# A change to a kernel

A Trainium2 kernel in raw Bass. Each change is traced through the code before it is run; then its result is given, and at the end why.

## The inputs

From the reference program:

~~~python
kernel_name = 'mk_recurrent_d2_jaxref_r4_41cfc6'
~~~

The reference program's inputs, by name, type and shape:

~~~text
L0_attn_x: float32 [4, 1024, 256]
L0_attn_qkv_w: float32 [256, 768]
L0_attn_qkv_b: float32 [768]
L0_attn_proj_w: float32 [256, 256]
L0_attn_proj_b: float32 [256]
L0_attn_rel_bias: float32 [127, 16]
L0_ffn_w_router: float32 [256, 32]
L0_ffn_w_gate: float32 [32, 256, 256]
L0_ffn_w_up: float32 [32, 256, 256]
L0_ffn_w_down: float32 [32, 256, 256]
L1_attn_Wq: float32 [256, 256]
L1_attn_bq: float32 [256]
L1_attn_Wk: float32 [256, 256]
L1_attn_bk: float32 [256]
L1_attn_Wv: float32 [256, 256]
L1_attn_bv: float32 [256]
L1_ffn_Wg: float32 [256, 8]
L1_ffn_bg: float32 [8]
L1_ffn_W1: float32 [8, 256, 1024]
L1_ffn_b1: float32 [8, 1024]
L1_ffn_W2: float32 [8, 1024, 256]
L1_ffn_b2: float32 [8, 256]
~~~

## The kernel

This version passes the check below. Parts that the changes do not touch are left out, as marked.

~~~python
import numpy as np
import concourse.bass as bass
from concourse import mybir
F32 = mybir.dt.float32
I32 = mybir.dt.int32
ALU = mybir.AluOpType
ACT = mybir.ActivationFunctionType
AX = mybir.AxisListType
P = 128
BATCH, SEQ, D = 4, 1024, 256
T = BATCH * SEQ
NT = T // P
KD = D // P
LN_EPS = 1e-5
HEADS, WIN = 16, 64
HD = D // HEADS
PAIRS = HEADS // 2
E0, F0 = 32, 256
CAP = -(-5 * T // (4 * E0))
SLOTS0 = E0 * CAP
E1, F1, TOPK = 8, 1024, 2
PAIR_SLOTS, SINGLE_SLOTS, PAIRS_BEFORE = T * TOPK // (2 * P), E1, 18
SLOT_TILES = [2] * PAIRS_BEFORE + [1] * SINGLE_SLOTS + [2] * (PAIR_SLOTS - PAIRS_BEFORE)
SLOT_AT = [*range(0, 2 * PAIRS_BEFORE, 2), *range(2 * PAIR_SLOTS, 2 * PAIR_SLOTS + SINGLE_SLOTS),
           *range(2 * PAIRS_BEFORE, 2 * PAIR_SLOTS, 2)]
NSLOT = len(SLOT_TILES)
TILES1 = sum(SLOT_TILES)
SLOTS1 = TILES1 * P
assert PAIRS_BEFORE % 2 == 0 and (T * TOPK + E1 * (P - 1)) // P <= TILES1
KF1, WEXP = F1 // P, KD * F1 + F1 // P * D + F1 // P + D
UNIT_EPS, TOPK_EPS = 1e-8, 1e-8
CONST_COLS = {}
def constants():
    p = np.arange(P)
    parts = [
# ... lines 36 to 40 left out
        ("iota0", np.tile(np.arange(E0), (P, 1))),
        ("iota0_low", np.tile(np.arange(E0) - E0, (P, 1))),
        ("iota1_low", np.tile(np.arange(E1) - E1, (P, 1))),
        ("token", (np.arange(NT) * P)[None, :] + p[:, None] + 1),
        ("row_no", np.tile(np.arange(P), (P, 1))),
        ("row_aside", T + 1 + np.arange(TILES1)[None, :] % 2 * P + p[:, None]),
        ("slot_start", np.tile(np.array(SLOT_AT) * P, (P, 1))),
    ]
    at = 0
# ... lines 50 to 63 left out
CONSTS = constants()
class Waits:
    def __init__(self, engine):
        self.engine, self.seen = engine, {}
    def wait_ge(self, sem, value):
        if self.seen.get(sem, 0) < value:
            self.engine.wait_ge(sem, value)
            self.seen[sem] = value
class Count:
    def __init__(self):
        self.n = 0
    def step(self):
        self.n += 1
        return 1
class Use:
    def __init__(self, bank, before, filled, emptied):
        self.bank, self.before, self.filled, self.emptied = bank, before, filled, emptied
class Banks:
    def __init__(self):
        self.fills, self.frees, self.use = [0] * 8, [0] * 8, {}
    def take(self, item, bank, frees=1):
        before = self.frees[bank]
        self.fills[bank] += 1
        self.frees[bank] += frees
        self.use[item] = Use(bank, before, self.fills[bank], self.frees[bank])
GT = 4 * CAP // P
GROUP = 4
UNITS, UW, UT, SR, PR0, STEPS = NT // 2, 4, 2 * P, 2, 3, 2 * NT
FIRST_TILES = 7
RR, TILES0, ROWS_AT_ONCE = 4, SLOTS0 // P, 8
FIRST_EXPERT_STEP = 8
POOL_STEPS = [*range(9), *range(50, STEPS)]
QUARTERS = NT // 4
def schedule0(banks):
    plan, turns = [], {"misc": 0, "gu": 0}
    def bank_of(kind):
        turns[kind] += 1
        return {"misc": (2, 3), "gu": (4, 5)}[kind][turns[kind] % 2]
    def add(what, *at):
        item = (what, *at)
        plan.append(item)
        if what in ("q", "v", "pturn", "oturn", "proj", "rows", "down"):
            banks.take(item, bank_of("misc"))
        elif what == "k":
            banks.take(item, bank_of("misc"), 2)
        elif what == "gu":
            banks.take(item, bank_of("gu"))
        elif what == "score":
            banks.take(item, at[0] % 2)
        elif what == "pv":
            banks.take((*item, 0), 6)
            banks.take((*item, 1), 7)
        elif what == "turn":
            layer, g = at
            for t in range(g, g + 8, 2):
                banks.take(("turn", layer, t // 2), (4, 5)[(t // 2) % 2])
        elif what == "logits0" and at[0] in (8, 24):
            banks.take(("logits0", at[0] // 16), 6 + at[0] // 16)
        elif what == "route0_count":
            for i in range(2):
                banks.take(("before0", i), 4 + i)
                banks.take(("total0", i), 6 + i)
        elif what == "route0_sum":
            banks.take(item, 4)
        elif what == "fold":
            for n in range(3):
                for c in range(KD):
                    banks.take(("wf", n, c), c)
            banks.take(("bf",), 2)
        elif what == "route1":
            banks.take(item, 4)
    def routing():
        for what in ("best", "hot", "count", "put", "rows", "sum", "known", "get", "gate"):
            add(f"route0_{what}")
            yield
# ... lines 139 to 191 left out
    def advance(generator, n=1):
        return [next(generator, generator) for _ in range(n)][-1] is generator
    route, ffn, combine = routing(), experts(), combination()
    def turned(g):
        add("turn", 0, g)
        add("logits0", g)
# ... lines 198 to 230 left out
    for _ in combine:
        pass
    return plan
CH = 2 * P
CHUNKS, PER_BATCH = T // CH, SEQ // CH
QQ, KK, VV = 0, 1, 2
HR, FIRST_H_BANK = 3, 2
WR = 3
XR = 3
YR = 6
ROW_GROUPS = [(k, t) for t in range(0, NT, ROWS_AT_ONCE) for k in range(TOPK)]
DX = D + E1
XS_AT = PAIRS_BEFORE + SINGLE_SLOTS
IN_ORDER = NSLOT - 8
PASS_AT_ONCE = 2
STORE_AT = IN_ORDER + QUARTERS // PASS_AT_ONCE + 1
FR, SR1, PR1 = 6, 3, 3
NO_ROW = 2 * T
def schedule1(banks):
    plan, turns = [], {"spectra": 0}
    def add(what, *at):
        item = (what, *at)
        plan.append(item)
        if what == "spectra":
            for n in (KK, VV, QQ):
                turns["spectra"] += 1
                banks.take(("spectra", at[0], n), turns["spectra"] % 2)
        elif what == "nyq_count":
            banks.take(("nyq_upto",), 2)
            banks.take(("nyq_total",), 3)
        elif what == "route1_count":
            banks.take(("before1",), 4)
            banks.take(("total1",), 5)
        elif what == "nyq_turn":
            banks.take(item, 6)
        elif what in ("rows_of", "inverse"):
            banks.take(item, 7)
        elif what == "xg_turn":
            banks.take(item, 6)
        elif what == "w1":
            if at[0] == 0:
                for c in range(HR):
                    banks.take((*item, c), FIRST_H_BANK + c)
        elif what == "w2":
            banks.take(item, 5)
# ... lines 276 to 286 left out
    for n in range(WR):
        add("load_weights", n)
    add("rows_of")
    for n in range(2):
        add("load_rows1", n)
    add("nyq_turn")
    add("spectra", 2)
    add("bind", 0)
    add("magnitudes", 1)
    add("route1_rest")
    add("xg_turn", 0)
    unstored = list(range(IN_ORDER, NSLOT))
    for n in range(NSLOT):
        ch = n + 1
        if n + 2 < NSLOT:
            add("load_rows1", n + 2)
        if n >= IN_ORDER:
            for q in range(QUARTERS)[PASS_AT_ONCE * (n - IN_ORDER):][:PASS_AT_ONCE]:
                add("load_pass", q)
        add("w1", n)
        if n + 1 < NSLOT:
            add("xg_turn", n + 1)
        passing = range(QUARTERS)[PASS_AT_ONCE * (n - 1 - IN_ORDER):][:PASS_AT_ONCE] if n > IN_ORDER else ()
        if n > IN_ORDER:
            add("final", n - 1)
        for q in passing:
            add("pass", q)
        if ch + 2 < CHUNKS:
            add("spectra", ch + 2)
        if ch < CHUNKS:
# ... lines 317 to 319 left out
            add("magnitudes", ch + 1)
        if ch - 1 < CHUNKS:
            add("inverse", ch - 1)
        for q in passing:
            add("store_pass", q)
        add("y1_out", n)
        if IN_ORDER <= n + 1 < NSLOT:
            add("load_sums", n + 1)
        if n + WR < NSLOT:
            add("load_weights", n + WR)
        if XS_AT <= n < XS_AT + QUARTERS:
            add("load_xs", n - XS_AT)
        if n >= STORE_AT:
            for _ in range(2):
                add("store_final", unstored.pop(0))
    for n in unstored[:-1]:
        add("store_final", n)
    add("final", NSLOT - 1)
    add("store_final", NSLOT - 1)
    add("last")
    return plan
def build(nc, a, out):
    top, SBUF_END = [16512], 229344
    def place(name, shape, dtype=F32):
        size = 4
        for n in shape[1:]:
            size *= n
        t = nc.alloc_sbuf_tensor_at(name, list(shape), dtype, offset=top[0])
        top[0] += -(-size // 32) * 32
        assert top[0] <= SBUF_END, (name, top[0])
        return t
    def dram(name, shape):
        return nc.dram_tensor(name, shape, F32, kind="Internal").ap()
    signal = nc.alloc_semaphore
    PS = nc.alloc_psum_tensor("PS", [P, 8, 512], F32)
# ... lines 355 to 359 left out
    free = [signal(f"bank{b}_free") for b in range(8)]
    xn0_dram, result0 = dram("xn0_dram", (T, D)), dram("result0", (SLOTS0, D))
    xn0_view = xn0_dram.rearrange("(t p) d -> p t d", p=P)
    xn_dram, sums = dram("xn_dram", (T, DX)), dram("sums", (T + 2 * P, D))
    wf_dram = dram("wf_dram", (P, 3 * KD * (D + 1)))
    xs_dram = dram("xs_dram", (T, 2 * D))
    x_view = a["x"].rearrange("(t p) d -> p t d", p=P)
    xs_view = xs_dram.rearrange("(t p) (h d) -> p h t d", p=P, h=2)
    x1_view = xs_view[:, 0, :, :]
    xn_view = xn_dram.rearrange("(t p) d -> p t d", p=P)
    out_view = out.rearrange("(t p) d -> p t d", p=P)
    sums_view = sums[0:T, :].rearrange("(t p) d -> p t d", p=P)
    const = place("const", [P, CONSTS[0].shape[1]])
    C = {n: const[:, lo:hi] for n, (lo, hi) in CONST_COLS.items()}
    ident = C["ident"]
# ... lines 375 to 377 left out
    token_of = place("token_of", [P, TILES1], I32)
    sum_to = place("sum_to", [P, TILES1], I32)
# ... lines 380 to 385 left out
    NB = D + 1
    RN = E1 + 3
# ... lines 388 to 394 left out
    X = place("X", [P, NT, D])
    xn_base = top[0]
    XN = place("XN", [P, NT, D])
    after_xn = top[0]
    XT = place("XT", [P, NT // 2, KD, 2 * P])
    s_base = top[0]
    S = place("S", [P, NT, D])
# ... lines 402 to 429 left out
    KB = place("KB", [P, KD, UW, 4, WIN])
    VW = 2 * HD + 1
    VB = place("VB", [P, 2, 2, PAIRS, 2, VW])
# ... lines 433 to 436 left out
    PT = place("PT", [P, 2, KD, 4, P])
    after_pt = top[0]
    inv_sum = place("inv_sum", [P, KD, 4, 2])
    O = place("O", [P, 2, PAIRS, HD])
    OT = place("OT", [P, 2, P])
# ... lines 442 to 487 left out
    slot_f = place("slot_f", [P, TOPK, NT])
    slot1 = place("slot1", [P, TOPK, NT], I32)
    weight1 = place("weight1", [P, TOPK, NT])
    number1 = place("number1", [P, TOPK, NT])
    turn_of = tmp1[:, 0:2 * TOPK * NT // E1, :].rearrange("p (a k n) e -> p a k (n e)", a=2, k=TOPK)
    weight_of = place("weight_of", [P, 2, NT, E1])
    tile_i = place("tile_i", [P, TOPK, NT], I32)
    tile_f = place("tile_f", [P, TOPK, NT])
    in_tile = place("in_tile", [P, TOPK, NT])
# ... lines 497 to 501 left out
    row_token = place("row_token", [P, TILES1])
# ... lines 503 to 515 left out
    Z = place("Z", [P, 3, 3, 2, CH])
    SQ = place("SQ", [P, 2, 3, 2, CH])
    MAG = place("MAG", [P, 3, 3, CH])
    PR = place("PR", [P, 2, 4, CH])
    RUN = place("RUN", [P, 2, 2, CH])
    U = place("U", [P, 2, 2, CH])
    s1 = place("s1", [P, 2, 2, D])
    KF = KF1
    top[0] = persistent_top
    WE = place("WE", [P, WR, WEXP])
# ... lines 526 to 528 left out
    b1 = [WE[:, i, KD * F1 + KF * D:KD * F1 + KF * D + KF] for i in range(WR)]
    b2 = [WE[:, i, WEXP - D:WEXP] for i in range(WR)]
    top[0] = persistent_top + -(-4 * WR * WEXP // 32) * 32
    xg = place("xg", [P, XR, 2, DX])
    xgT = place("xgT", [P, 2, KD, 2 * P])
    chosen = place("chosen", [P, NSLOT, E1])
    part_w = place("part_w", [P, 2, 2, E1])
    slot_w = place("slot_w", [P, 2, 2])
    assert top[0] <= after_xn
    top[0] = s_base
    hT = place("hT", [P, 2, KF, 2 * P])
    y1 = place("y1", [P, YR, 2, D])
    so_far = place("so_far", [P, 2, 2, D])
    assert top[0] <= work
    top[0] = after_xn
    xs = [place(f"xs{q}", [P, 2, 4, D]) for q in range(QUARTERS // 2)]
    assert top[0] <= s_base
    top[0] = work
    xs += [place(f"xs{q}", [P, 2, 4, D]) for q in range(QUARTERS // 2, QUARTERS)]
    sums_of = place("sums_of", [P, PR1, 4, D])
    gate_of = place("gate_of", [P, 4, D])
    xs_of = place("xs_of", [P, SR1, 2, 2 * D])
    fin = place("fin", [P, FR, 2, D])
    const_in = signal("const_in")
    x_in = [signal(f"x{q}_in") for q in range(QUARTERS)]
# ... lines 554 to 560 left out
    route, count_ready, reset_ready = signal("route"), signal("count_ready"), signal("reset_ready")
# ... lines 562 to 579 left out
    x1_saved, xn_saved = signal("x1_saved"), signal("xn_saved")
    def wait_layer0_end(w):
        u = use["proj", NT - 1]
        w.wait_ge(free[u.bank], u.emptied)
        for i in range(2):
            w.wait_ge(y0_out[i], 16 * E0)
# ... lines 586 to 589 left out
    centered1, exp1_ready, hot1_ready, slot1_ready = signal("centered1"), signal("exp1_ready"), signal("hot1_ready"), signal("slot1_ready")
# ... lines 591 to 595 left out
    rows_cut, hot_tile_found, hot_tile_ready = signal("rows_cut"), signal("hot_tile_found"), signal("hot_tile_ready")
    hot_row_ready, hot_used = signal("hot_row_ready"), signal("hot_used")
    row_step, rows_ready, number_step = signal("row_step"), signal("rows_ready"), signal("number_step")
    we_in = [signal(f"weights{i}_in") for i in range(WR)]
    xg_in = [signal(f"xg{i}_in") for i in range(XR)]
    y1_out = signal("y1_out")
    sums_zeroed, weights_saved = signal("sums_zeroed"), signal("weights_saved")
    weight_step, chosen_ready, slot_w_step, y_biased, y_summed = (signal("weight_step"), signal("chosen_ready"),
                                                                  signal("slot_w_step"), signal("y_biased"), signal("y_summed"))
    so_far_in = [signal(f"so_far{i}_in") for i in range(2)]
    gated_pass, gate_step, pass_ready, pass_stored = (signal("gated_pass"), signal("gate_step"), signal("pass_ready"),
                                                      signal("pass_stored"))
    xs_of_in = [signal(f"xs_of{i}_in") for i in range(SR1)]
    gated_fin, fin_step, fin_ready = signal("gated_fin"), signal("fin_step"), signal("fin_ready")
    stored = [signal(f"stored{i}") for i in range(2)]
    def wait_x_free(w):
        w.wait_ge(x1_saved, 16 * QUARTERS)
        w.wait_ge(xn_saved, 16 * (NT // 8))
        last = use["turn", 1, NT // 2 - 1]
        w.wait_ge(full[last.bank], last.filled)
    def wait_rows_known(w):
        w.wait_ge(rows_ready, 3)
        w.wait_ge(weights_saved, 16)
        w.wait_ge(chosen_ready, 1)
    def wait_attn1_end(w):
        for i in range(2):
            w.wait_ge(s1_saved[i], 16 * (CHUNKS // 2))
        w.wait_ge(ran, 2 * CHUNKS)
        w.wait_ge(summed, 2 * CHUNKS)
    def wait_sums(w, n):
        w.wait_ge(y1_out, 16 * sum(SLOT_TILES[:n + 1]))
    def tensor(e):
        w = Waits(e)
        def fill_from(u):
            w.wait_ge(free[u.bank], u.before)
        def emptied(item):
            w.wait_ge(free[use[item].bank], use[item].emptied)
        def turn(layer, g):
            w.wait_ge(const_in, 16)
            for pair in range(g // 2, g // 2 + 4):
                u = use["turn", layer, pair]
                fill_from(u)
                out_v = PS[:, u.bank, :].rearrange("p (k n) -> p k n", k=KD)
                for k in range(KD):
                    for j in range(2):
                        w.wait_ge(ln_xn, NT * layer + 2 * pair + j + 1)
                        m = e.transpose(out_v[:, k, j * P:(j + 1) * P], XN[:, 2 * pair + j, k * P:(k + 1) * P], ident)
                m.then_inc(full[u.bank], 1)
# ... lines 644 to 819 left out
        for what, *at in plan1:
# ... lines 821 to 875 left out
            elif what == "xg_turn":
# ... lines 877 to 880 left out
                out_v = PS[:, u.bank, :].rearrange("p (k n) -> p k n", k=KD)
                for j in range(SLOT_TILES[n]):
                    for k in range(KD):
                        m = e.transpose(out_v[:, k, j * P:(j + 1) * P], xg[:, n % XR, j, k * P:(k + 1) * P], ident)
                m.then_inc(full[u.bank], 1)
            elif what == "w1":
                n, = at
# ... lines 888 to 910 left out
    def vector(e):
        w = Waits(e)
        step, nyq_n, inv_n, bind_n = Count(), Count(), Count(), Count()
        def filled_by(u):
            w.wait_ge(full[u.bank], u.filled)
# ... lines 916 to 941 left out
        def over_experts(v, n_e):
            return v.unsqueeze(2).to_broadcast([P, NT, n_e])
        def over_tiles(v, n_e):
            return v.unsqueeze(1).to_broadcast([P, NT, n_e])
        def routed():
            w.wait_ge(route, step.n)
        def first_best(scores, best, iota_low, n_e, tmp, hot, first):
            routed()
            e.tensor_tensor(tmp, scores, over_experts(best, n_e), ALU.is_equal).then_inc(route, step.step())
            routed()
            e.scalar_tensor_tensor(out=tmp, in0=tmp, scalar=-float(n_e), in1=over_tiles(iota_low, n_e), op0=ALU.mult,
                                   op1=ALU.add).then_inc(route, step.step())
            routed()
            e.tensor_reduce(first, tmp, AX.X, ALU.min).then_inc(route, step.step())
            routed()
            e.tensor_scalar(first, first, float(n_e), None, ALU.add).then_inc(route, step.step())
            routed()
            return e.tensor_tensor(hot, over_tiles(iota_low, n_e), over_experts(first, n_e), ALU.is_equal)
        def make_reset(reset):
            e.memset(reset, 1.0).then_inc(route, step.step())
            routed()
            e.memset(reset[:, :, 0:1], 0.0).then_inc(reset_ready, 1)
# ... lines 964 to 986 left out
        for what, *at in plan0:
# ... lines 988 to 1151 left out
            elif what == "proj":
                t, = at
                u = use["proj", t]
                filled_by(u)
                w.wait_ge(sums_zeroed, 16)
                if t >= FIRST_TILES:
                    w.wait_ge(gate_ready, 1)
                    w.wait_ge(rows0_known, 1)
# ... lines 1160 to 1199 left out
        def nyq_done():
            w.wait_ge(nyq_step, nyq_n.n)
        def inv_done():
            w.wait_ge(inv_step, inv_n.n)
        for what, *at in plan1:
# ... lines 1205 to 1274 left out
            elif what == "route1_slots":
# ... lines 1276 to 1319 left out
                    e.tensor_reduce(slot_f[:, k, :], tmp1[:, :, :], AX.X, ALU.add).then_inc(route, step.step())
                routed()
                e.tensor_copy(slot1[:, :, :], slot_f[:, :, :]).then_inc(slot1_ready, 1)
                for i, (least, shift) in enumerate(((PAIRS_BEFORE * 2 * P, SINGLE_SLOTS * P),
                                                    (PAIR_SLOTS * 2 * P, -(PAIR_SLOTS - PAIRS_BEFORE) * 2 * P - SINGLE_SLOTS * P))):
                    e.tensor_scalar(turn_of[:, i, :, :], slot_f[:, :, :], float(least), float(shift), ALU.is_ge,
                                    ALU.mult).then_inc(number_step, 1)
                w.wait_ge(number_step, 2)
                e.tensor_tensor(turn_of[:, 0, :, :], turn_of[:, 0, :, :], turn_of[:, 1, :, :], ALU.add).then_inc(number_step, 1)
                w.wait_ge(number_step, 3)
                e.tensor_tensor(turn_of[:, 0, :, :], turn_of[:, 0, :, :], slot_f[:, :, :], ALU.add).then_inc(number_step, 1)
                w.wait_ge(number_step, 4)
                for k in range(TOPK):
                    e.tensor_tensor(number1[:, k, :], turn_of[:, 0, k, :], turn_of[:, 0, 1 - k, :], ALU.is_gt).then_inc(
                        number_step, 1)
                w.wait_ge(slot1_ready, 1)
                e.tensor_scalar(tile_i[:, :, :], slot1[:, :, :], P.bit_length() - 1, None, ALU.logical_shift_right).then_inc(
                    route, step.step())
                routed()
                e.tensor_copy(tile_f[:, :, :], tile_i[:, :, :]).then_inc(route, step.step())
                routed()
                e.scalar_tensor_tensor(out=in_tile[:, :, :], in0=tile_f[:, :, :], scalar=-float(P), in1=slot_f[:, :, :],
                                       op0=ALU.mult, op1=ALU.add).then_inc(rows_cut, 1)
                w.wait_ge(number_step, 4 + TOPK)
                e.scalar_tensor_tensor(out=number1[:, :, :], in0=number1[:, :, :], scalar=float(T),
                                       in1=C["token"].unsqueeze(1).to_broadcast([P, TOPK, NT]), op0=ALU.mult,
                                       op1=ALU.add).then_inc(rows_cut, 1)
# ... lines 1347 to 1370 left out
            elif what == "rows_of":
# ... lines 1372 to 1396 left out
                e.tensor_tensor(row_empty[:, :], row_empty[:, :], C["row_aside"], ALU.mult).then_inc(row_step, 1)
                e.tensor_scalar(row_later[:, :], row_later[:, :], -float(NO_ROW), float(NO_ROW), ALU.mult,
                                ALU.add).then_inc(row_step, 1)
                e.tensor_scalar(row_v[:, :], row_token[:, :], 0.0, None, ALU.max).then_inc(row_step, 1)
                w.wait_ge(row_step, 7)
                e.tensor_copy(token_of[:, :], row_v[:, :]).then_inc(rows_ready, 1)
                e.tensor_tensor(row_to[:, 0, :], row_empty[:, :], row_token[:, :], ALU.add).then_inc(row_step, 1)
                e.tensor_tensor(row_to[:, 1, :], row_later[:, :], row_v[:, :], ALU.add).then_inc(row_step, 1)
                w.wait_ge(row_step, 9)
                e.tensor_copy(sum_to[:, :], row_to[:, 0, :]).then_inc(rows_ready, 1)
                e.tensor_copy(out_to[:, :], row_to[:, 1, :]).then_inc(rows_ready, 1)
            elif what == "route1_weights":
# ... lines 1409 to 1475 left out
            elif what == "w2":
# ... lines 1477 to 1479 left out
                w.wait_ge(chosen_ready, 1)
                if n >= 2:
                    w.wait_ge(y_summed, sum(SLOT_TILES[:n - 1]))
                e.tensor_tensor(part_w[:, i, 0:tiles, :], xg[:, n % XR, 0:tiles, D:DX],
                                chosen[:, n, :].unsqueeze(1).to_broadcast([P, tiles, E1]), ALU.mult).then_inc(slot_w_step, 1)
                w.wait_ge(slot_w_step, 2 * n + 1)
                e.tensor_reduce(slot_w[:, i, 0:tiles], part_w[:, i, 0:tiles, :], AX.X, ALU.add).then_inc(slot_w_step, 1)
# ... lines 1487 to 1497 left out
                for j in range(tiles):
                    if n < IN_ORDER:
                        e.tensor_scalar(y1[:, n % YR, j, :], y1[:, n % YR, j, :], slot_w[:, i, j:j + 1], None,
                                        ALU.mult).then_inc(y_summed, 1)
                    else:
                        w.wait_ge(so_far_in[i], 16 * sum(SLOT_TILES[IN_ORDER + (n - IN_ORDER) % 2:n + 1:2]))
                        e.scalar_tensor_tensor(out=y1[:, n % YR, j, :], in0=y1[:, n % YR, j, :],
                                               scalar=slot_w[:, i, j:j + 1], in1=so_far[:, i, j, :], op0=ALU.mult,
                                               op1=ALU.add).then_inc(y_summed, 1)
            elif what == "pass":
                q, = at
# ... lines 1509 to 1531 left out
    def scalar(e):
        w = Waits(e)
        def filled_by(u):
            w.wait_ge(full[u.bank], u.filled)
# ... lines 1536 to 1673 left out
        for what, *at in plan1:
# ... lines 1675 to 1738 left out
            elif what == "final":
                n, = at
                i, nth = n % FR, n - IN_ORDER
                w.wait_ge(y_summed, sum(SLOT_TILES[:n + 1]))
                if n - FR >= IN_ORDER:
                    w.wait_ge(stored[n % 2], 16 * sum(SLOT_TILES[IN_ORDER + n % 2:n - FR + 1:2]))
                e.activation(fin[:, i, 0:SLOT_TILES[n], :], y1[:, n % YR, 0:SLOT_TILES[n], :], ACT.Tanh, bias=0.0,
                             scale=0.5).then_inc(gated_fin, 1)
    def gpsimd(e):
        w = Waits(e)
        def load_rows0(n):
            w.wait_ge(rows0_known, 1)
            w.wait_ge(xn0_saved, 16 * (NT // 8))
            w.wait_ge(ln_xn, NT)
            if n >= RR:
                u = use["rows", n - RR]
                w.wait_ge(full[u.bank], u.filled)
            e.indirect_dma_start(
                out=rows0[:, n % RR, :], out_offset=None, in_=xn0_dram,
                in_offset=bass.IndirectOffsetOnAxis(ap=token0_of[:, n:n + 1], axis=0), bounds_check=T - 1,
                oob_is_err=False).then_inc(rows_in[n % RR], 16)
        e.memset(S[:, 0, :], 0.0).then_inc(filled, 1)
        w.wait_ge(filled, 1)
        w.wait_ge(x_in[-1], 16)
        e.dma_start(sums.rearrange("(p r) d -> p r d", p=P),
                    S[:, 0:1, :].to_broadcast([P, NT + 2, D])).then_inc(sums_zeroed, 16)
        e.memset(KB[:, :, :, :, :], 0.0).then_inc(filled, 1)
        e.memset(VB[:, :, :, :, :, :], 0.0).then_inc(filled, 1)
        w.wait_ge(filled, 3)
# ... lines 1768 to 1813 left out
        for what, *at in plan1:
# ... lines 1815 to 1831 left out
            elif what == "load_rows1":
                n, = at
                w.wait_ge(rows_ready, 1)
                if n < XR:
                    wait_x_free(w)
                    w.wait_ge(weights_saved, 16)
                else:
                    last = use["xg_turn", n - XR]
                    w.wait_ge(full[last.bank], last.filled)
                    w.wait_ge(slot_w_step, 2 * (n - XR) + 1)
                for j in range(SLOT_TILES[n]):
                    tile = SLOT_AT[n] + j
                    e.indirect_dma_start(
                        out=xg[:, n % XR, j, :], out_offset=None, in_=xn_dram,
                        in_offset=bass.IndirectOffsetOnAxis(ap=token_of[:, tile:tile + 1], axis=0), bounds_check=T - 1,
                        oob_is_err=False).then_inc(xg_in[n % XR], 16)
            elif what == "y1_out":
                n, = at
                w.wait_ge(rows_ready, 3)
                w.wait_ge(y_summed, sum(SLOT_TILES[:n + 1]))
                if n == 0:
                    w.wait_ge(sums_zeroed, 16)
                elif n < IN_ORDER:
                    wait_sums(w, n - 1)
                else:
                    for q in range(min(PASS_AT_ONCE * (n + 1 - IN_ORDER), QUARTERS)):
                        w.wait_ge(x_in[q], 80)
                for j in range(SLOT_TILES[n]):
                    tile = SLOT_AT[n] + j
                    e.indirect_dma_start(
                        out=sums, out_offset=bass.IndirectOffsetOnAxis(ap=sum_to[:, tile:tile + 1], axis=0),
                        in_=y1[:, n % YR, j, :], in_offset=None, bounds_check=T + 2 * P - 1, oob_is_err=True,
                        compute_op=ALU.add if n < IN_ORDER else ALU.bypass).then_inc(y1_out, 16)
            elif what == "load_sums":
                n, = at
                w.wait_ge(rows_ready, 1)
                wait_sums(w, n - 1)
                w.wait_ge(y_summed, sum(SLOT_TILES[:n - 1]))
                for j in range(SLOT_TILES[n]):
                    tile = SLOT_AT[n] + j
                    e.indirect_dma_start(
                        out=so_far[:, n % 2, j, :], out_offset=None, in_=sums[0:T, :],
                        in_offset=bass.IndirectOffsetOnAxis(ap=token_of[:, tile:tile + 1], axis=0), bounds_check=T - 1,
                        oob_is_err=False).then_inc(so_far_in[n % 2], 16)
                if n >= IN_ORDER:
                    r = n % SR1
                    wait_attn1_end(w)
                    w.wait_ge(x1_saved, 16 * QUARTERS)
                    if n - SR1 >= IN_ORDER:
                        w.wait_ge(fin_ready, n - SR1 - IN_ORDER + 1)
                    for j in range(SLOT_TILES[n]):
                        tile = SLOT_AT[n] + j
                        e.indirect_dma_start(
                            out=xs_of[:, r, j, :], out_offset=None, in_=xs_dram,
                            in_offset=bass.IndirectOffsetOnAxis(ap=token_of[:, tile:tile + 1], axis=0), bounds_check=T - 1,
                            oob_is_err=False).then_inc(xs_of_in[r], 16)
            elif what == "store_final":
                n, = at
                i = n % FR
# ... lines 1891 to 1893 left out
                for j in range(SLOT_TILES[n]):
                    tile = SLOT_AT[n] + j
                    e.indirect_dma_start(
                        out=out, out_offset=bass.IndirectOffsetOnAxis(ap=out_to[:, tile:tile + 1], axis=0),
                        in_=fin[:, i, j, :], in_offset=None, bounds_check=T - 1, oob_is_err=False).then_inc(stored[n % 2], 16)
            elif what == "last":
                for i in range(2):
                    w.wait_ge(stored[i], 16 * sum(SLOT_TILES[IN_ORDER + i::2]))
    def sync(e):
        w = Waits(e)
        def load_gate_up(ex):
            if ex >= 2:
                u = use["gu", ex - 2, 1]
                w.wait_ge(full[u.bank], u.filled)
            for n, name in enumerate(("w_gate", "w_up")):
                e.dma_start(wgt0[:, ex % 2, n, :, :], a[name][ex].rearrange("(k p) n -> p k n", p=P)).then_inc(gu_in[ex % 2], 16)
        def load_down(ex):
            if ex >= 2:
                u = use["down", ex - 2]
                w.wait_ge(full[u.bank], u.filled)
            e.dma_start(wgt0[:, ex % 2, 2, :, :], a["w_down"][ex].rearrange("(k p) n -> p k n", p=P)).then_inc(dn_in[ex % 2], 16)
# ... lines 1915 to 1960 left out
                q, = at
                w.wait_ge(x1_ready, q + 1)
                e.dma_start(x1_view[:, 4 * q:4 * q + 4, :], X[:, 4 * q:4 * q + 4, :]).then_inc(x1_saved, 16)
        def load_xs(q):
            four = slice(4 * q, 4 * q + 4)
            for half in range(2):
                e.dma_start(xs[q][:, half, :, :], xs_view[:, half, four, :]).then_inc(x_in[q], 16)
        for what, *at in plan1:
            if what == "layer1_first":
                u = use["v", UNITS - 1]
# ... lines 1971 to 2024 left out
def kernel(**inputs):
# ... lines 2026 to 2051 left out
    for name, v in data.items():
        arrays[f"in_{name}"] = np.ascontiguousarray(v)
        a[name] = nc.dram_tensor(f"in_{name}", v.shape, mybir.dt.from_np(v.dtype), kind="ExternalInput").ap()
    out = nc.dram_tensor("out", (T, D), F32, kind="ExternalOutput").ap()
# ... lines 2056 to 2059 left out
~~~

## The check

Each version is built for the chip and then run in the instruction-level simulator with its race detector on. The run must end, and the outputs must be finite and agree with the reference within bounds. A version can fail by a data race, a semaphore race, a deadlock, NaN or inf, wrong values, a read of memory that it has not written, or a refusal by the build. The simulator fills memory that was never written with NaN and refuses most reads of bytes that still belong to an earlier tile. The race detector takes semaphore waits and drains, with what follows from them, as order. Queue order serves between TensorE's matmuls and transposes, except in the row-tile case below; on another engine it does not order a compute instruction's write after an earlier compute instruction's read, whatever the distance. It also counts as data races, when nothing orders them, two engines on one PSUM bank and 32-partition quadrant, reads included; two matmuls from different row tiles of one tiling mode into one bank and quadrant; and two Pool instructions in which different Q7 cores both read or both write the same 16 partitions, the cores being counted from each operand's start partition. A wait on an engine's compute instruction covers its earlier compute instructions. Most reads of SBUF or PSUM bytes last written under another tensor's name are refused, padding included.

## Change 1, to the kernel above

~~~diff
--- before.py
+++ after.py
@@ -20,9 +20,10 @@
 SLOTS0 = E0 * CAP
 E1, F1, TOPK = 8, 1024, 2
 PAIR_SLOTS, SINGLE_SLOTS, PAIRS_BEFORE = T * TOPK // (2 * P), E1, 18
-SLOT_TILES = [2] * PAIRS_BEFORE + [1] * SINGLE_SLOTS + [2] * (PAIR_SLOTS - PAIRS_BEFORE)
-SLOT_AT = [*range(0, 2 * PAIRS_BEFORE, 2), *range(2 * PAIR_SLOTS, 2 * PAIR_SLOTS + SINGLE_SLOTS),
-           *range(2 * PAIRS_BEFORE, 2 * PAIR_SLOTS, 2)]
+MIXED = range(PAIRS_BEFORE, PAIRS_BEFORE + SINGLE_SLOTS)
+SLOT_TILES = [2] * PAIRS_BEFORE + [1, 2] * SINGLE_SLOTS + [2] * (PAIR_SLOTS - MIXED.stop)
+SLOT_AT = [*range(0, 2 * MIXED.start, 2), *[at for n in MIXED for at in (2 * PAIR_SLOTS + n - MIXED.start, 2 * n)],
+           *range(2 * MIXED.stop, 2 * PAIR_SLOTS, 2)]
 NSLOT = len(SLOT_TILES)
 TILES1 = sum(SLOT_TILES)
 SLOTS1 = TILES1 * P
@@ -43,7 +44,7 @@
         ("iota1_low", np.tile(np.arange(E1) - E1, (P, 1))),
         ("token", (np.arange(NT) * P)[None, :] + p[:, None] + 1),
         ("row_no", np.tile(np.arange(P), (P, 1))),
-        ("row_aside", T + 1 + np.arange(TILES1)[None, :] % 2 * P + p[:, None]),
+        ("row_aside", 3 * T + 1 + np.arange(TILES1)[None, :] % 2 * P + p[:, None]),
         ("slot_start", np.tile(np.array(SLOT_AT) * P, (P, 1))),
     ]
     at = 0
@@ -236,15 +237,14 @@
 QQ, KK, VV = 0, 1, 2
 HR, FIRST_H_BANK = 3, 2
 WR = 3
-XR = 3
+XR = 4
 YR = 6
 ROW_GROUPS = [(k, t) for t in range(0, NT, ROWS_AT_ONCE) for k in range(TOPK)]
 DX = D + E1
-XS_AT = PAIRS_BEFORE + SINGLE_SLOTS
-IN_ORDER = NSLOT - 8
+XS_AT = PAIRS_BEFORE
+IN_ORDER = NSLOT - 6
 PASS_AT_ONCE = 2
-STORE_AT = IN_ORDER + QUARTERS // PASS_AT_ONCE + 1
-FR, SR1, PR1 = 6, 3, 3
+FR, SR1, PR1 = 5, 2, 3
 NO_ROW = 2 * T
 def schedule1(banks):
     plan, turns = [], {"spectra": 0}
@@ -287,7 +287,7 @@
     for n in range(WR):
         add("load_weights", n)
     add("rows_of")
-    for n in range(2):
+    for n in range(XR - 1):
         add("load_rows1", n)
     add("nyq_turn")
     add("spectra", 2)
@@ -295,22 +295,21 @@
     add("magnitudes", 1)
     add("route1_rest")
     add("xg_turn", 0)
-    unstored = list(range(IN_ORDER, NSLOT))
+    def passes(n):
+        return range(QUARTERS)[PASS_AT_ONCE * (n - IN_ORDER):][:PASS_AT_ONCE] if n >= IN_ORDER else ()
     for n in range(NSLOT):
         ch = n + 1
-        if n + 2 < NSLOT:
-            add("load_rows1", n + 2)
-        if n >= IN_ORDER:
-            for q in range(QUARTERS)[PASS_AT_ONCE * (n - IN_ORDER):][:PASS_AT_ONCE]:
-                add("load_pass", q)
+        if n + XR - 1 < NSLOT:
+            add("load_rows1", n + XR - 1)
+        for q in passes(n):
+            add("load_pass", q)
+        for q in passes(n - 1):
+            add("pass", q)
         add("w1", n)
         if n + 1 < NSLOT:
             add("xg_turn", n + 1)
-        passing = range(QUARTERS)[PASS_AT_ONCE * (n - 1 - IN_ORDER):][:PASS_AT_ONCE] if n > IN_ORDER else ()
         if n > IN_ORDER:
             add("final", n - 1)
-        for q in passing:
-            add("pass", q)
         if ch + 2 < CHUNKS:
             add("spectra", ch + 2)
         if ch < CHUNKS:
@@ -320,19 +319,17 @@
             add("magnitudes", ch + 1)
         if ch - 1 < CHUNKS:
             add("inverse", ch - 1)
-        for q in passing:
-            add("store_pass", q)
-        add("y1_out", n)
+        if n + 1 < NSLOT:
+            add("y1_out", n)
         if IN_ORDER <= n + 1 < NSLOT:
             add("load_sums", n + 1)
+        for q in passes(n - 1):
+            add("store_pass", q)
         if n + WR < NSLOT:
             add("load_weights", n + WR)
-        if XS_AT <= n < XS_AT + QUARTERS:
-            add("load_xs", n - XS_AT)
-        if n >= STORE_AT:
-            for _ in range(2):
-                add("store_final", unstored.pop(0))
-    for n in unstored[:-1]:
+        if XS_AT <= n < XS_AT + 2 * QUARTERS and n < IN_ORDER:
+            add("load_xs", *divmod(n - XS_AT, 2))
+    for n in range(IN_ORDER, NSLOT - 1):
         add("store_final", n)
     add("final", NSLOT - 1)
     add("store_final", NSLOT - 1)
@@ -360,15 +357,15 @@
     free = [signal(f"bank{b}_free") for b in range(8)]
     xn0_dram, result0 = dram("xn0_dram", (T, D)), dram("result0", (SLOTS0, D))
     xn0_view = xn0_dram.rearrange("(t p) d -> p t d", p=P)
-    xn_dram, sums = dram("xn_dram", (T, DX)), dram("sums", (T + 2 * P, D))
+    xn_dram, table = dram("xn_dram", (T, DX)), dram("table", (3 * T + 2 * P, D))
     wf_dram = dram("wf_dram", (P, 3 * KD * (D + 1)))
-    xs_dram = dram("xs_dram", (T, 2 * D))
+    of_token = table[0:3 * T, :].rearrange("(t h) d -> t (h d)", h=3)
     x_view = a["x"].rearrange("(t p) d -> p t d", p=P)
-    xs_view = xs_dram.rearrange("(t p) (h d) -> p h t d", p=P, h=2)
+    xs_view = table[0:3 * T, :].rearrange("(t p h) d -> p h t d", p=P, h=3)
     x1_view = xs_view[:, 0, :, :]
     xn_view = xn_dram.rearrange("(t p) d -> p t d", p=P)
     out_view = out.rearrange("(t p) d -> p t d", p=P)
-    sums_view = sums[0:T, :].rearrange("(t p) d -> p t d", p=P)
+    sums_view = xs_view[:, 2, :, :]
     const = place("const", [P, CONSTS[0].shape[1]])
     C = {n: const[:, lo:hi] for n, (lo, hi) in CONST_COLS.items()}
     ident = C["ident"]
@@ -529,7 +526,7 @@
     b1 = [WE[:, i, KD * F1 + KF * D:KD * F1 + KF * D + KF] for i in range(WR)]
     b2 = [WE[:, i, WEXP - D:WEXP] for i in range(WR)]
     top[0] = persistent_top + -(-4 * WR * WEXP // 32) * 32
-    xg = place("xg", [P, XR, 2, DX])
+    xg = [place(f"xg{i}", [P, 2, DX]) for i in range(XR - 1)]
     xgT = place("xgT", [P, 2, KD, 2 * P])
     chosen = place("chosen", [P, NSLOT, E1])
     part_w = place("part_w", [P, 2, 2, E1])
@@ -538,7 +535,7 @@
     top[0] = s_base
     hT = place("hT", [P, 2, KF, 2 * P])
     y1 = place("y1", [P, YR, 2, D])
-    so_far = place("so_far", [P, 2, 2, D])
+    xg.append(place(f"xg{XR - 1}", [P, 2, DX]))
     assert top[0] <= work
     top[0] = after_xn
     xs = [place(f"xs{q}", [P, 2, 4, D]) for q in range(QUARTERS // 2)]
@@ -547,7 +544,7 @@
     xs += [place(f"xs{q}", [P, 2, 4, D]) for q in range(QUARTERS // 2, QUARTERS)]
     sums_of = place("sums_of", [P, PR1, 4, D])
     gate_of = place("gate_of", [P, 4, D])
-    xs_of = place("xs_of", [P, SR1, 2, 2 * D])
+    xs_of = place("xs_of", [P, SR1, 2, 3 * D])
     fin = place("fin", [P, FR, 2, D])
     const_in = signal("const_in")
     x_in = [signal(f"x{q}_in") for q in range(QUARTERS)]
@@ -602,12 +599,11 @@
     sums_zeroed, weights_saved = signal("sums_zeroed"), signal("weights_saved")
     weight_step, chosen_ready, slot_w_step, y_biased, y_summed = (signal("weight_step"), signal("chosen_ready"),
                                                                   signal("slot_w_step"), signal("y_biased"), signal("y_summed"))
-    so_far_in = [signal(f"so_far{i}_in") for i in range(2)]
     gated_pass, gate_step, pass_ready, pass_stored = (signal("gated_pass"), signal("gate_step"), signal("pass_ready"),
                                                       signal("pass_stored"))
     xs_of_in = [signal(f"xs_of{i}_in") for i in range(SR1)]
     gated_fin, fin_step, fin_ready = signal("gated_fin"), signal("fin_step"), signal("fin_ready")
-    stored = [signal(f"stored{i}") for i in range(2)]
+    stored = [signal(f"stored{i}") for i in range(FR)]
     def wait_x_free(w):
         w.wait_ge(x1_saved, 16 * QUARTERS)
         w.wait_ge(xn_saved, 16 * (NT // 8))
@@ -881,7 +877,7 @@
                 out_v = PS[:, u.bank, :].rearrange("p (k n) -> p k n", k=KD)
                 for j in range(SLOT_TILES[n]):
                     for k in range(KD):
-                        m = e.transpose(out_v[:, k, j * P:(j + 1) * P], xg[:, n % XR, j, k * P:(k + 1) * P], ident)
+                        m = e.transpose(out_v[:, k, j * P:(j + 1) * P], xg[n % XR][:, j, k * P:(k + 1) * P], ident)
                 m.then_inc(full[u.bank], 1)
             elif what == "w1":
                 n, = at
@@ -1153,7 +1149,7 @@
                 t, = at
                 u = use["proj", t]
                 filled_by(u)
-                w.wait_ge(sums_zeroed, 16)
+                w.wait_ge(sums_zeroed, 32)
                 if t >= FIRST_TILES:
                     w.wait_ge(gate_ready, 1)
                     w.wait_ge(rows0_known, 1)
@@ -1320,27 +1316,26 @@
                     e.tensor_reduce(slot_f[:, k, :], tmp1[:, :, :], AX.X, ALU.add).then_inc(route, step.step())
                 routed()
                 e.tensor_copy(slot1[:, :, :], slot_f[:, :, :]).then_inc(slot1_ready, 1)
-                for i, (least, shift) in enumerate(((PAIRS_BEFORE * 2 * P, SINGLE_SLOTS * P),
-                                                    (PAIR_SLOTS * 2 * P, -(PAIR_SLOTS - PAIRS_BEFORE) * 2 * P - SINGLE_SLOTS * P))):
-                    e.tensor_scalar(turn_of[:, i, :, :], slot_f[:, :, :], float(least), float(shift), ALU.is_ge,
-                                    ALU.mult).then_inc(number_step, 1)
+                w.wait_ge(slot1_ready, 1)
+                e.tensor_scalar(tile_i[:, :, :], slot1[:, :, :], P.bit_length() - 1, None, ALU.logical_shift_right).then_inc(
+                    route, step.step())
+                routed()
+                e.tensor_copy(tile_f[:, :, :], tile_i[:, :, :]).then_inc(route, step.step())
+                routed()
+                e.scalar_tensor_tensor(out=in_tile[:, :, :], in0=tile_f[:, :, :], scalar=-float(P), in1=slot_f[:, :, :],
+                                       op0=ALU.mult, op1=ALU.add).then_inc(rows_cut, 1)
+                last_pair, aside = 2 * PAIR_SLOTS, 2 * MIXED.start - 0.5 - 2 * 2 * PAIR_SLOTS
+                e.tensor_scalar(turn_of[:, 1, :, :], tile_f[:, :, :], float(last_pair), None, ALU.is_ge).then_inc(number_step, 1)
+                w.wait_ge(number_step, 1)
+                e.scalar_tensor_tensor(out=turn_of[:, 0, :, :], in0=tile_f[:, :, :], scalar=aside, in1=turn_of[:, 1, :, :],
+                                       op0=ALU.add, op1=ALU.mult).then_inc(number_step, 1)
                 w.wait_ge(number_step, 2)
-                e.tensor_tensor(turn_of[:, 0, :, :], turn_of[:, 0, :, :], turn_of[:, 1, :, :], ALU.add).then_inc(number_step, 1)
+                e.tensor_tensor(turn_of[:, 0, :, :], turn_of[:, 0, :, :], tile_f[:, :, :], ALU.add).then_inc(number_step, 1)
                 w.wait_ge(number_step, 3)
-                e.tensor_tensor(turn_of[:, 0, :, :], turn_of[:, 0, :, :], slot_f[:, :, :], ALU.add).then_inc(number_step, 1)
-                w.wait_ge(number_step, 4)
                 for k in range(TOPK):
                     e.tensor_tensor(number1[:, k, :], turn_of[:, 0, k, :], turn_of[:, 0, 1 - k, :], ALU.is_gt).then_inc(
                         number_step, 1)
-                w.wait_ge(slot1_ready, 1)
-                e.tensor_scalar(tile_i[:, :, :], slot1[:, :, :], P.bit_length() - 1, None, ALU.logical_shift_right).then_inc(
-                    route, step.step())
-                routed()
-                e.tensor_copy(tile_f[:, :, :], tile_i[:, :, :]).then_inc(route, step.step())
-                routed()
-                e.scalar_tensor_tensor(out=in_tile[:, :, :], in0=tile_f[:, :, :], scalar=-float(P), in1=slot_f[:, :, :],
-                                       op0=ALU.mult, op1=ALU.add).then_inc(rows_cut, 1)
-                w.wait_ge(number_step, 4 + TOPK)
+                w.wait_ge(number_step, 3 + TOPK)
                 e.scalar_tensor_tensor(out=number1[:, :, :], in0=number1[:, :, :], scalar=float(T),
                                        in1=C["token"].unsqueeze(1).to_broadcast([P, TOPK, NT]), op0=ALU.mult,
                                        op1=ALU.add).then_inc(rows_cut, 1)
@@ -1398,11 +1393,12 @@
                 e.tensor_scalar(row_later[:, :], row_later[:, :], -float(NO_ROW), float(NO_ROW), ALU.mult,
                                 ALU.add).then_inc(row_step, 1)
                 e.tensor_scalar(row_v[:, :], row_token[:, :], 0.0, None, ALU.max).then_inc(row_step, 1)
-                w.wait_ge(row_step, 7)
+                e.tensor_scalar(row_token[:, :], row_token[:, :], 3.0, 2.0, ALU.mult, ALU.add).then_inc(row_step, 1)
+                w.wait_ge(row_step, 8)
                 e.tensor_copy(token_of[:, :], row_v[:, :]).then_inc(rows_ready, 1)
                 e.tensor_tensor(row_to[:, 0, :], row_empty[:, :], row_token[:, :], ALU.add).then_inc(row_step, 1)
                 e.tensor_tensor(row_to[:, 1, :], row_later[:, :], row_v[:, :], ALU.add).then_inc(row_step, 1)
-                w.wait_ge(row_step, 9)
+                w.wait_ge(row_step, 10)
                 e.tensor_copy(sum_to[:, :], row_to[:, 0, :]).then_inc(rows_ready, 1)
                 e.tensor_copy(out_to[:, :], row_to[:, 1, :]).then_inc(rows_ready, 1)
             elif what == "route1_weights":
@@ -1480,7 +1476,7 @@
                 w.wait_ge(chosen_ready, 1)
                 if n >= 2:
                     w.wait_ge(y_summed, sum(SLOT_TILES[:n - 1]))
-                e.tensor_tensor(part_w[:, i, 0:tiles, :], xg[:, n % XR, 0:tiles, D:DX],
+                e.tensor_tensor(part_w[:, i, 0:tiles, :], xg[n % XR][:, 0:tiles, D:DX],
                                 chosen[:, n, :].unsqueeze(1).to_broadcast([P, tiles, E1]), ALU.mult).then_inc(slot_w_step, 1)
                 w.wait_ge(slot_w_step, 2 * n + 1)
                 e.tensor_reduce(slot_w[:, i, 0:tiles], part_w[:, i, 0:tiles, :], AX.X, ALU.add).then_inc(slot_w_step, 1)
@@ -1500,9 +1496,9 @@
                         e.tensor_scalar(y1[:, n % YR, j, :], y1[:, n % YR, j, :], slot_w[:, i, j:j + 1], None,
                                         ALU.mult).then_inc(y_summed, 1)
                     else:
-                        w.wait_ge(so_far_in[i], 16 * sum(SLOT_TILES[IN_ORDER + (n - IN_ORDER) % 2:n + 1:2]))
+                        w.wait_ge(xs_of_in[i], 16 * sum(SLOT_TILES[IN_ORDER + (n - IN_ORDER) % SR1:n + 1:SR1]))
                         e.scalar_tensor_tensor(out=y1[:, n % YR, j, :], in0=y1[:, n % YR, j, :],
-                                               scalar=slot_w[:, i, j:j + 1], in1=so_far[:, i, j, :], op0=ALU.mult,
+                                               scalar=slot_w[:, i, j:j + 1], in1=xs_of[:, i, j, 2 * D:3 * D], op0=ALU.mult,
                                                op1=ALU.add).then_inc(y_summed, 1)
             elif what == "pass":
                 q, = at
@@ -1741,7 +1737,7 @@
                 i, nth = n % FR, n - IN_ORDER
                 w.wait_ge(y_summed, sum(SLOT_TILES[:n + 1]))
                 if n - FR >= IN_ORDER:
-                    w.wait_ge(stored[n % 2], 16 * sum(SLOT_TILES[IN_ORDER + n % 2:n - FR + 1:2]))
+                    w.wait_ge(stored[i], 16 * sum(t for m, t in enumerate(SLOT_TILES) if IN_ORDER <= m < n and m % FR == i))
                 e.activation(fin[:, i, 0:SLOT_TILES[n], :], y1[:, n % YR, 0:SLOT_TILES[n], :], ACT.Tanh, bias=0.0,
                              scale=0.5).then_inc(gated_fin, 1)
     def gpsimd(e):
@@ -1760,8 +1756,10 @@
         e.memset(S[:, 0, :], 0.0).then_inc(filled, 1)
         w.wait_ge(filled, 1)
         w.wait_ge(x_in[-1], 16)
-        e.dma_start(sums.rearrange("(p r) d -> p r d", p=P),
-                    S[:, 0:1, :].to_broadcast([P, NT + 2, D])).then_inc(sums_zeroed, 16)
+        e.dma_start(table[0:3 * T, :].rearrange("(p r h) d -> p r h d", p=P, h=3)[:, :, 2, :],
+                    S[:, 0:1, :].to_broadcast([P, NT, D])).then_inc(sums_zeroed, 16)
+        e.dma_start(table[3 * T:, :].rearrange("(p r) d -> p r d", p=P),
+                    S[:, 0:1, :].to_broadcast([P, 2, D])).then_inc(sums_zeroed, 16)
         e.memset(KB[:, :, :, :, :], 0.0).then_inc(filled, 1)
         e.memset(VB[:, :, :, :, :, :], 0.0).then_inc(filled, 1)
         w.wait_ge(filled, 3)
@@ -1835,6 +1833,8 @@
                 if n < XR:
                     wait_x_free(w)
                     w.wait_ge(weights_saved, 16)
+                    if n == XR - 1:
+                        wait_rows_known(w)
                 else:
                     last = use["xg_turn", n - XR]
                     w.wait_ge(full[last.bank], last.filled)
@@ -1842,7 +1842,7 @@
                 for j in range(SLOT_TILES[n]):
                     tile = SLOT_AT[n] + j
                     e.indirect_dma_start(
-                        out=xg[:, n % XR, j, :], out_offset=None, in_=xn_dram,
+                        out=xg[n % XR][:, j, :], out_offset=None, in_=xn_dram,
                         in_offset=bass.IndirectOffsetOnAxis(ap=token_of[:, tile:tile + 1], axis=0), bounds_check=T - 1,
                         oob_is_err=False).then_inc(xg_in[n % XR], 16)
             elif what == "y1_out":
@@ -1850,7 +1850,7 @@
                 w.wait_ge(rows_ready, 3)
                 w.wait_ge(y_summed, sum(SLOT_TILES[:n + 1]))
                 if n == 0:
-                    w.wait_ge(sums_zeroed, 16)
+                    w.wait_ge(sums_zeroed, 32)
                 elif n < IN_ORDER:
                     wait_sums(w, n - 1)
                 else:
@@ -1859,32 +1859,24 @@
                 for j in range(SLOT_TILES[n]):
                     tile = SLOT_AT[n] + j
                     e.indirect_dma_start(
-                        out=sums, out_offset=bass.IndirectOffsetOnAxis(ap=sum_to[:, tile:tile + 1], axis=0),
-                        in_=y1[:, n % YR, j, :], in_offset=None, bounds_check=T + 2 * P - 1, oob_is_err=True,
+                        out=table, out_offset=bass.IndirectOffsetOnAxis(ap=sum_to[:, tile:tile + 1], axis=0),
+                        in_=y1[:, n % YR, j, :], in_offset=None, bounds_check=3 * T + 2 * P - 1, oob_is_err=True,
                         compute_op=ALU.add if n < IN_ORDER else ALU.bypass).then_inc(y1_out, 16)
             elif what == "load_sums":
                 n, = at
                 w.wait_ge(rows_ready, 1)
                 wait_sums(w, n - 1)
-                w.wait_ge(y_summed, sum(SLOT_TILES[:n - 1]))
+                r = n % SR1
+                wait_attn1_end(w)
+                w.wait_ge(x1_saved, 16 * QUARTERS)
+                if n - SR1 >= IN_ORDER:
+                    w.wait_ge(fin_ready, n - SR1 - IN_ORDER + 1)
                 for j in range(SLOT_TILES[n]):
                     tile = SLOT_AT[n] + j
                     e.indirect_dma_start(
-                        out=so_far[:, n % 2, j, :], out_offset=None, in_=sums[0:T, :],
+                        out=xs_of[:, r, j, :], out_offset=None, in_=of_token,
                         in_offset=bass.IndirectOffsetOnAxis(ap=token_of[:, tile:tile + 1], axis=0), bounds_check=T - 1,
-                        oob_is_err=False).then_inc(so_far_in[n % 2], 16)
-                if n >= IN_ORDER:
-                    r = n % SR1
-                    wait_attn1_end(w)
-                    w.wait_ge(x1_saved, 16 * QUARTERS)
-                    if n - SR1 >= IN_ORDER:
-                        w.wait_ge(fin_ready, n - SR1 - IN_ORDER + 1)
-                    for j in range(SLOT_TILES[n]):
-                        tile = SLOT_AT[n] + j
-                        e.indirect_dma_start(
-                            out=xs_of[:, r, j, :], out_offset=None, in_=xs_dram,
-                            in_offset=bass.IndirectOffsetOnAxis(ap=token_of[:, tile:tile + 1], axis=0), bounds_check=T - 1,
-                            oob_is_err=False).then_inc(xs_of_in[r], 16)
+                        oob_is_err=False).then_inc(xs_of_in[r], 16)
             elif what == "store_final":
                 n, = at
                 i = n % FR
@@ -1895,10 +1887,10 @@
                     tile = SLOT_AT[n] + j
                     e.indirect_dma_start(
                         out=out, out_offset=bass.IndirectOffsetOnAxis(ap=out_to[:, tile:tile + 1], axis=0),
-                        in_=fin[:, i, j, :], in_offset=None, bounds_check=T - 1, oob_is_err=False).then_inc(stored[n % 2], 16)
+                        in_=fin[:, i, j, :], in_offset=None, bounds_check=T - 1, oob_is_err=False).then_inc(stored[i], 16)
             elif what == "last":
-                for i in range(2):
-                    w.wait_ge(stored[i], 16 * sum(SLOT_TILES[IN_ORDER + i::2]))
+                for i in range(FR):
+                    w.wait_ge(stored[i], 16 * sum(t for n, t in enumerate(SLOT_TILES) if IN_ORDER <= n and n % FR == i))
     def sync(e):
         w = Waits(e)
         def load_gate_up(ex):
@@ -1961,10 +1953,8 @@
                 q, = at
                 w.wait_ge(x1_ready, q + 1)
                 e.dma_start(x1_view[:, 4 * q:4 * q + 4, :], X[:, 4 * q:4 * q + 4, :]).then_inc(x1_saved, 16)
-        def load_xs(q):
-            four = slice(4 * q, 4 * q + 4)
-            for half in range(2):
-                e.dma_start(xs[q][:, half, :, :], xs_view[:, half, four, :]).then_inc(x_in[q], 16)
+        def load_xs(q, half):
+            e.dma_start(xs[q][:, half, :, :], xs_view[:, half, 4 * q:4 * q + 4, :]).then_inc(x_in[q], 16)
         for what, *at in plan1:
             if what == "layer1_first":
                 u = use["v", UNITS - 1]
~~~

### Trace

1. Hunks in the diff's order.
- Constants: `SLOT_TILES` and `SLOT_AT` interleave single and pair slots.
- `row_aside` is based on 3T; XR 4, IN_ORDER NSLOT-6, XS_AT 18, FR 5, SR1 2.
- schedule1: three first row loads; `pass` comes before `w1`; the last `y1_out` is dropped; `load_xs` is split by half; `store_final` moves to the end.
- DRAM: `sums` and `xs_dram` merge into `table` of 3T+2P rows, viewed as `of_token`, `xs_view`, `sums_view`.
- SBUF: `xg` becomes a list whose fourth buffer sits in the S region; `so_far` goes; `xs_of` is 3D wide.
- Semaphores: `so_far_in` is removed, `stored` has FR entries, `sums_zeroed` reaches 32.
- Vector: the turn arithmetic works on `tile_f`; `row_token` gets an in-place 3x+2; `row_step` waits become 8 and 10; `w2` reads `xs_of`.
- Scalar: `final` waits on `stored[i]`.
- Pool: two zeroing DMAs, `wait_rows_known` at n = 3, one gather in `load_sums`, scatter into `table`.
- Sync: `load_xs(q, half)`.

2. Slots. PAIR_SLOTS = 4096*2/256 = 32 and MIXED = 18..25. `SLOT_TILES` has 18 + 16 + 6 = 40 entries and 36 + 24 + 12 = 72 tiles. `SLOT_AT` starts 0..34, then 64, 36, 65, 38, ..., 71, 50, then 52..62, which is 40 entries covering tiles 0..71 once. IN_ORDER = 34, so slots 34..39 are all pairs.

3. Does the new turn rank copies correctly? `aside` = 36 - 0.5 - 128 = -92.5. For tile 64+i the result is 2(64+i) - 92.5 = 35.5 + 2i, between pair tile 35+2i and 36+2i. That matches the slot order at i = 0 (35.5) and i = 7 (49.5). An ordinary tile keeps its number, as the indicator is 0. Copies of a token lie with different experts, so in different tiles, given expert starts on tile boundaries (the padding in the assert fits this). The strict `is_gt` marks exactly one.

4. Order in that block. `number_step` runs 1 (is_ge), 2 (stt), 3 (add), then 5 after two compares. The waits are 1, 2, 3 and `3 + TOPK` = 5. `turn_of` aliases `tmp1`, last read by the reduces into `slot_f`; `routed()` before the `slot1` copy closes that write-after-read. `tile_f` is complete through the `routed()` before `in_tile`. A wait on `number_step` in the omitted lines cannot be seen.

5. Row numbers. For a real row, `row_token` t gives 3t+2, the third part in `of_token` and in `sums_view`. For an empty row -1 gives -1; adding 3T+1+... gives 3T..3T+255, within `bounds_check=3 * T + 2 * P - 1`. The values are right, and `out_to` still uses `row_v` with the untripled token.

6. Order of the new instruction. The printed sequence is:
`e.tensor_scalar(row_v[:, :], row_token[:, :], 0.0, None, ALU.max).then_inc(row_step, 1)`
`e.tensor_scalar(row_token[:, :], row_token[:, :], 3.0, 2.0, ...).then_inc(row_step, 1)`
The first reads all 72 columns of `row_token` and raises `row_step` to 7. The second overwrites the same columns. What makes the write wait for the read? No `wait_ge` stands between them. The former `wait_ge(row_step, 7)` came after the `row_v` line; its successor `wait_ge(row_step, 8)` comes after both. Any wait in the omitted lines lies before `row_v` is issued and cannot cover its read. The check states that queue order on an engine other than TensorE does not order a write after an earlier read. The Trainium skill's VectorE page describes a DRAIN between operations, but calls it a start-to-start gap that does not replace a semaphore. This is an unordered pair on `row_token`.

7. Is such a pair covered by something implied? Elsewhere Vector waits for its own reads before reuse: `w2` waits `y_summed` to `sum(SLOT_TILES[:n - 1])` before rewriting `part_w` and `slot_w` of parity i, whose reader is Vector itself. The pair in step 6 has no such line. The new operation's own in-place read is not the issue; the earlier reader is.

8. Remaining buffers. `xg[3]` takes 2*264*4 = 2112 bytes where `so_far` took 8192/2... corrected in the next step.

9. `so_far` was 2*2*256*4 = 4096 bytes, so the S region shrinks by 1984. `xs_of` is 2*2*768*4 = 12288 bytes, the same as 3*2*512*4. `fin` falls by 2048. No space limit is approached by these.

10. First write of `xg[3]`: `load_rows1` 3 at loop n = 0 waits `wait_x_free` and `wait_rows_known` (rows_ready 3, weights_saved 16, chosen_ready 1). Later reuse waits for the transpose's `full` and `slot_w_step` 2(n-4)+1. Whether S is dead by then depends partly on lines left out.

11. Sums. Zeroing covers 128*32 rows of part 2 and 256 trailing rows, each +16. `proj` and `y1_out` 0 wait 32, so both reads of `S[:, 0, :]` and both writes are done. `x1_saved` stores touch part 0, disjoint bytes.

12. `load_sums` 34 runs after `y1_out` 33 and waits its completion, then writes `xs_of[0]`. Slot 36 reuses it and waits `fin_ready` 1, while `final` 34 is planned in loop 35 before that load; no cycle appears. Slot 39 uses parity 1 with counts over 35, 37, 39 = 6 tiles, value 96, matching three loads. For slots 36 to 39 the removed `y_summed` wait is implied by the same `fin_ready`, since `final` waits `y_summed`.

13. `stored`: slot 39 has i = 4 and waits 32 for slot 34, which is stored before `final` 39. `last` sums 34 and 39 to 64 on that semaphore. `load_xs` runs at n = 18..33, 16 halves, so each `x_in[q]` still gets 32 from it. Guards in the sync branch are left out.

14. Weighing. Values, counts and sizes agree in the printed lines. The one open pair is the read of `row_token` by `row_v` followed by its in-place rewrite on Vector with no wait, present on every schedule. The forecast is a data race reported there, before values are compared.

Verdict before the run: it fails with a data race (chance of passing: 8 in 100).

### Result

The version passed the check.

## Why change 1 passed

A near version failed with a data race:

~~~text
RaceCondition: Single-core race (core 0)
WRITE(fin_191) without proper synchronization with prior op READ(fin_191) that updates stored0 to 16, but this WRITE only waited on stored0 >= 0. The prior op is SDMA packets on SWDGE queue 0 (qPoolDynamic) engines 0,1,2,3,4,5,6,7,8,9,10,11,12,13,14,15 (#292 on engine 0).
Prior Instruction I-11386 :  PL DMACopy out=[dt.float32@out_set:[[256, 4096], [1, 256]]] in=[dt.float32@fin_191_set+2048:[[2560, 128], [1, 256]], dt.int32@out_to_55_set+52:[[72, 128], [1, 1]], R[Pool_val_4095_11384]] queue=qPoolDynamic mode=Copy oob_is_err=False cce_op=AluOpType.bypass single_packet=False ant_dge_precooked=False  update:S[stored0]+=16
[cut]
~~~

From that version to this one:

~~~diff
--- before.py
+++ after.py
@@ -604,5 +604,5 @@
     xs_of_in = [signal(f"xs_of{i}_in") for i in range(SR1)]
     gated_fin, fin_step, fin_ready = signal("gated_fin"), signal("fin_step"), signal("fin_ready")
-    stored = [signal(f"stored{i}") for i in range(2)]
+    stored = [signal(f"stored{i}") for i in range(FR)]
     def wait_x_free(w):
         w.wait_ge(x1_saved, 16 * QUARTERS)
@@ -1738,5 +1738,5 @@
                 w.wait_ge(y_summed, sum(SLOT_TILES[:n + 1]))
                 if n - FR >= IN_ORDER:
-                    w.wait_ge(stored[n % 2], 16 * sum(SLOT_TILES[IN_ORDER + n % 2:n - FR + 1:2]))
+                    w.wait_ge(stored[i], 16 * sum(t for m, t in enumerate(SLOT_TILES) if IN_ORDER <= m < n and m % FR == i))
                 e.activation(fin[:, i, 0:SLOT_TILES[n], :], y1[:, n % YR, 0:SLOT_TILES[n], :], ACT.Tanh, bias=0.0,
                              scale=0.5).then_inc(gated_fin, 1)
@@ -1888,8 +1888,8 @@
                     e.indirect_dma_start(
                         out=out, out_offset=bass.IndirectOffsetOnAxis(ap=out_to[:, tile:tile + 1], axis=0),
-                        in_=fin[:, i, j, :], in_offset=None, bounds_check=T - 1, oob_is_err=False).then_inc(stored[n % 2], 16)
+                        in_=fin[:, i, j, :], in_offset=None, bounds_check=T - 1, oob_is_err=False).then_inc(stored[i], 16)
             elif what == "last":
-                for i in range(2):
-                    w.wait_ge(stored[i], 16 * sum(SLOT_TILES[IN_ORDER + i::2]))
+                for i in range(FR):
+                    w.wait_ge(stored[i], 16 * sum(t for n, t in enumerate(SLOT_TILES) if IN_ORDER <= n and n % FR == i))
     def sync(e):
         w = Waits(e)
~~~

The easiest place to break is the reuse of `fin` slots. `FR` falls from 6 to 5, so slot 39 writes `fin` index 4 over slot 34, whose two scatters must have finished reading.

The near version kept the parity semaphores. For n = 39 it waits on `stored[1]` for `SLOT_TILES[35:35:2]`, an empty sum, so 0. Slot 34 increments `stored[0]`. The message shows this: the reader is at offset +2048 (4 * 2 * 256 elements) with `out_to` column 52, which is `SLOT_AT[34]`, and the writer "only waited on stored0 >= 0". With `FR` = 6, n and n - 6 share a parity. In the kernel before the change `IN_ORDER` was 32, so slots 38 and 39 reused the `fin` places of 32 and 33, and the old wait named the reader's semaphore with its full 32.

This version increments `stored[i]` with `i = n % FR`. `final` 39 waits on `stored[4]` for the tiles of slots m in 34..38 with m % 5 == 4. That is slot 34 only, two tiles, 32: the full count of both DMAs. The Trainium skill's DMA page says only the full increment means that the data has landed. `last` waits for 64 on `stored[4]` and 32 on each other one.

The rule that decides the case comes from the code and the message: a compute engine's rewrite of a slot that a DMA reads must wait on the semaphore that DMA raises, or come after another wait or a drain from which that reader's completion follows.

The trace in hindsight. Step 6 went wrong. It took `row_v`'s read of `row_token` followed by the in-place `e.tensor_scalar(row_token[:, :], row_token[:, :], 3.0, 2.0, ...)` as a certain reported race. The adjacency is real and no `wait_ge` stands between the lines, and the check's wording on a write after an earlier read would cover it. The run reported nothing there, and neither the message nor the printed code says why. On the chip the Trainium skill gives VectorE a strict FIFO and says the DRAIN warning concerns a read after a write. The trace cited that warning for a pair of the opposite kind. What the chip does with this pair is not run.

Step 7 supports step 6 with one example, `part_w` and `slot_w`, which does not show that every Vector reuse needs a wait. Step 14 called the pair present on every schedule.

Step 13 visited the real risk and its 32 and 64 recount correctly. Steps 2 to 5, 9, 11 and 12 also recount. Step 12's "three loads" are six gathers.

To carry over. When a ring's depth changes, recompute for the first reused slot which semaphore its last reader raises and the exact value waited for. Per-parity semaphores waited on by the new slot's own parity name the last reader's semaphore only while the depth is even.
